# A change to a kernel

A Trainium2 kernel in Tile. Each change is traced through the code before it is run; then its result is given, and at the end why.

## The inputs

From the reference program:

~~~python
kernel_name = 'mk_seq_preln_d4_jaxref_r8_3be235'
~~~

The reference program's inputs, by name, type and shape:

~~~text
L0_attn_x: float32 [2, 1024, 128]
L0_attn_ln_g: float32 [128]
L0_attn_ln_b: float32 [128]
L0_attn_W_in: float32 [128, 512]
L0_attn_conv_w: float32 [256, 4]
L0_attn_conv_b: float32 [256]
L0_attn_W_xp: float32 [256, 40]
L0_attn_W_dt: float32 [8, 256]
L0_attn_b_dt: float32 [256]
L0_attn_A_log: float32 [256, 16]
L0_attn_D_param: float32 [256]
L0_attn_W_out: float32 [256, 128]
L0_attn_res_scale: float32 [1]
L0_ffn_wg: float32 [32, 128]
L0_ffn_w1: float32 [32, 128, 128]
L0_ffn_w2: float32 [32, 128, 128]
L0_ffn_w3: float32 [32, 128, 128]
L0_ffn_sw1: float32 [128, 128]
L0_ffn_sw2: float32 [128, 128]
L0_ffn_sw3: float32 [128, 128]
L1_attn_wq: float32 [128, 128]
L1_attn_w_down: float32 [128, 64]
L1_attn_wk_up: float32 [64, 128]
L1_attn_wv_up: float32 [64, 128]
L1_attn_wo: float32 [128, 128]
L1_ffn_router_w: float32 [128, 8]
L1_ffn_router_b: float32 [8]
L1_ffn_w1: float32 [8, 128, 512]
L1_ffn_b1: float32 [8, 512]
L1_ffn_w2: float32 [8, 512, 128]
L1_ffn_b2: float32 [8, 128]
L1_ffn_ow1: float32 [128, 512]
L1_ffn_ob1: float32 [512]
L1_ffn_ow2: float32 [512, 128]
L1_ffn_ob2: float32 [128]
L2_attn_Wq: float32 [128, 128]
L2_attn_Wk: float32 [128, 128]
L2_attn_Wv: float32 [128, 128]
L2_attn_Wo: float32 [128, 128]
L2_ffn_weight: float32 [128, 128]
L2_ffn_alpha: float32 [1]
L2_ffn_bias: float32 [128]
L3_attn_qkv_w: float32 [128, 384]
L3_attn_qkv_b: float32 [384]
L3_attn_qn_scale: float32 [8]
L3_attn_qn_bias: float32 [8]
L3_attn_kn_scale: float32 [8]
L3_attn_kn_bias: float32 [8]
L3_attn_ttt_gate: float32 [128, 512]
L3_attn_ttt_val: float32 [128, 512]
L3_attn_ttt_proj: float32 [512, 128]
L3_attn_proj_w: float32 [128, 128]
L3_attn_proj_b: float32 [128]
L3_ffn_router_w: float32 [7, 128]
L3_ffn_w_gate: float32 [7, 128, 512]
L3_ffn_w_up: float32 [7, 128, 512]
L3_ffn_w_down: float32 [7, 512, 128]
L3_ffn_sw_gate: float32 [1, 128, 512]
L3_ffn_sw_up: float32 [1, 128, 512]
L3_ffn_sw_down: float32 [1, 512, 128]
~~~

## The kernel

This version passes the check below. Parts that the changes do not touch are left out, as marked.

~~~python
from contextlib import ExitStack
import numpy as np
import concourse.bass as bass
import concourse.tile as tile
from concourse import mybir
from concourse.ap import dram_disjoint_views
F32 = mybir.dt.float32
BF16 = mybir.dt.bfloat16
I32 = mybir.dt.int32
AF = mybir.ActivationFunctionType
ALU = mybir.AluOpType
AX = mybir.AxisListType
PSUM = bass.MemoryType.PSUM
DRAM = bass.MemoryType.DRAM
P = 128
N = 2048
NT = N // P
D = 128
B = 2
L = 1024
TPB = L // P
CH = 512
NCHUNK = N // CH
EPS = 1e-5
NEG = -1e30
_CONST_COLS = [
    ("ident", 128),
    ("upper", 128),
    ("bandq", 192),
    ("bandk", 192),
    ("rowq", 128),
# ... lines 32 to 37 stand in the diff
TAB = sum(w for _, w in _CONST_COLS[:-2])
def _constants():
    r = np.arange(P)
    parts = {}
    parts["ident"] = np.eye(P)
    parts["upper"] = (r[:, None] < r[None, :]).astype(np.float32)
    c = np.arange(192)
    for name, q, k in (("bandq", r[:, None], c[None, :] - 64), ("bandk", c[None, :], r[:, None])):
        parts[name] = np.where((k <= q) & (k >= q - 63), 0.0, NEG)
    page = np.arange(4)
    for name in ("rowq", "rowk"):
        parts[name] = np.zeros((P, P))
    parts["rowk"][0:3] = 1.0
    parts["rowq"][3:7] = (r[:, None] // 32 == page).T
    parts["rowk"][3:7] = np.where(r[:, None] // 32 > page, NEG, 0.0).T
    inv = 1.0 / 10000.0 ** (np.arange(0, 8, 2, dtype=np.float32) / 8)
    ang = np.outer(np.arange(L, dtype=np.float32), inv).astype(np.float32)
    parts["cos"] = np.tile(np.repeat(np.cos(ang).T, 2, 0), (16, 1))
# ... lines 56 to 61 stand in the diff
class Net:
    def __init__(self, ctx, tc, a, out):
        self.ctx, self.tc, self.nc, self.a, self.out = ctx, tc, tc.nc, a, out
        self.turn = 0
    def pool(self, ctx, name, bufs=1, **kw):
        return ctx.enter_context(self.tc.tile_pool(name=name, bufs=bufs, **kw))
    def psum(self, ctx, name, bufs=1):
        return self.pool(ctx, name, bufs, space=PSUM)
    def evac(self, out, in_):
        self.turn ^= 1
        if self.turn:
            self.nc.vector.tensor_copy(out, in_)
        else:
            self.nc.scalar.copy(out, in_)
    def mm(self, out, lhsT, rhs, start=True, stop=True):
        self.nc.tensor.matmul(out, lhsT, rhs, start=start, stop=stop)
    def tr(self, out, in_):
        n = in_.shape[0]
        self.nc.tensor.transpose(out, in_, self.ident[:n, :n])
    def row(self, pool, src, width, tag):
        t = pool.tile([P, width], F32, tag=tag, name=tag)
        self.nc.sync.dma_start(t, src.partition_broadcast(P))
        return t
    def ln_tiles(self, pool, tag):
        return (
            pool.tile([P, NT, 6], F32, tag=tag + "st", name=tag + "st"),
            pool.tile([P, NT, 2], F32, tag=tag + "mv", name=tag + "mv"),
            pool.tile([P, 2, NT], F32, tag=tag + "rs", name=tag + "rs"),
        )
    def ln_group(self, x, out, tiles, g):
        nc = self.nc
        st, mv, rstd = tiles
        s = slice(4 * g, 4 * g + 4)
        for i in range(4 * g, 4 * g + 4):
# ... lines 96 to 102 left out
        for i in range(4 * g, 4 * g + 4):
            if i % 2:
                nc.vector.tensor_scalar(
                    out[:, i, :], x[:, i, :], mv[:, i, 0:1], rstd[:, 0, i : i + 1],
                    ALU.subtract, ALU.mult,
                )
            else:
                nc.scalar.activation(
                    out[:, i, :], x[:, i, :], AF.Identity,
                    bias=rstd[:, 1, i : i + 1], scale=rstd[:, 0, i : i + 1],
                )
    def layernorm(self, x, out, pool, tag):
        tiles = self.ln_tiles(pool, tag)
        for g in range(NT // 4):
            self.ln_group(x, out, tiles, g)
    def transpose_tokens(self, src, dst, ps, tag="tp"):
        for g in range(NT // 4):
            t = ps.tile([P, CH], F32, tag=tag, name=tag)
            for j in range(4):
                self.tr(t[:, j * P : (j + 1) * P], src[:, 4 * g + j, :])
            self.evac(dst[:, g * CH : (g + 1) * CH], t)
    def softmax(self, src, out, G, pool):
        nc = self.nc
        mx = pool.tile([P, NT], F32, tag="smx", name="smx")
        nc.vector.tensor_reduce(mx, src, AX.X, ALU.max)
        nc.vector.tensor_tensor(out, src, mx.unsqueeze(2).to_broadcast([P, NT, G]), ALU.subtract)
        nc.scalar.activation(out, out, AF.Exp)
        nc.vector.tensor_reduce(mx, out, AX.X, ALU.add)
        nc.vector.reciprocal(mx, mx)
        nc.vector.tensor_tensor(out, out, mx.unsqueeze(2).to_broadcast([P, NT, G]), ALU.mult)
    def topk_mask(self, vals, k, G, seg, pool, tag):
        nc = self.nc
        m8 = pool.tile([P, NT, 8], F32, tag=tag + "m8", name=tag + "m8")
        for i in range(NT):
            nc.vector.max(m8[:, i, :], vals[:, i, :])
        thr = m8[:, :, k - 1 : k].to_broadcast([P, NT, G])
        sel = pool.tile([P, NT, G], F32, tag=tag + "sel", name=tag + "sel")
        eq = pool.tile([P, NT, G], F32, tag=f"tk_eq{G}", name="tk_eq")
        cum = pool.tile([P, NT, G], F32, tag=f"tk_cum{G}", name="tk_cum")
        need = pool.tile([P, NT], F32, tag="tk_need", name="tk_need")
        nc.vector.tensor_tensor(sel, vals, thr, ALU.is_gt)
        nc.vector.tensor_tensor(eq, vals, thr, ALU.is_equal)
        nc.vector.tensor_reduce(need, sel, AX.X, ALU.add)
        nc.vector.tensor_scalar(need, need, -1.0, float(k), ALU.mult, ALU.add)
        nc.vector.tensor_tensor_scan(
            cum.rearrange("p n g -> p (n g)"), seg.rearrange("p n g -> p (n g)"),
            eq.rearrange("p n g -> p (n g)"), 0.0, ALU.mult, ALU.add,
        )
        nc.vector.tensor_tensor(cum, cum, need.unsqueeze(2).to_broadcast([P, NT, G]), ALU.is_le)
        nc.vector.tensor_tensor(eq, eq, cum, ALU.mult)
        nc.vector.tensor_tensor(sel, sel, eq, ALU.add)
        return sel, m8
    def positions(self, sel, E, pool, ps):
        nc = self.nc
        flat = sel.rearrange("p n e -> p (n e)")
        inc = ps.tile([P, NT, E], F32, tag="pos_in", name="pos_in")
        tot = ps.tile([P, NT, E], F32, tag="pos_tot", name="pos_tot")
        self.mm(inc.rearrange("p n e -> p (n e)"), self.upper, flat)
        self.mm(tot.rearrange("p n e -> p (n e)"), self.ones, flat)
        pos = pool.tile([P, NT, E], F32, tag="pos", name="pos")
        nc.vector.memset(pos[:, 0, :], 0.0)
        for i in range(1, NT):
            nc.vector.tensor_tensor(pos[:, i, :], pos[:, i - 1, :], tot[:, i - 1, :], ALU.add)
        nc.vector.tensor_tensor(pos, pos, inc, ALU.add)
        return pos
    def segments(self, pool, G):
        seg = pool.tile([P, NT, G], F32, tag=f"seg{G}", name=f"seg{G}")
# ... lines 170 to 172 left out
    def slots(self, v, shape, none, pool, tag):
        nc = self.nc
        f = pool.tile(shape, F32, tag=tag + "f", name=tag + "f")
        i = pool.tile(shape, I32, tag=tag + "i", name=tag + "i")
        nc.vector.tensor_scalar(f, v, 0.0, float(none + 1), ALU.is_equal, ALU.mult)
# ... lines 178 to 180 left out
    def setup(self):
# ... lines 182 to 189 left out
        at = 0
        for n, w in _CONST_COLS[:-2]:
            setattr(self, n, tab[:, at : at + w])
            at += w
        self.eye = c.tile([P, P], BF16, tag="eye", name="eye")
        nc.vector.tensor_copy(self.eye, self.ident)
        self.ones = c.tile([P, P], F32, tag="ones", name="ones")
        nc.gpsimd.memset(self.ones, 1.0)
        self.zeros = c.tile([P, 2, D], F32, tag="zeros", name="zeros")
        nc.gpsimd.memset(self.zeros, 0.0)
# ... lines 200 to 202 left out
        self.dram = self.pool(self.ctx, "dram", space=DRAM)
        self.none = self.dram.tile([3, 4 * L], BF16, name="none", tag="none")
        nc.sync.dma_start(self.none.rearrange("r (p n) -> (r p) n", p=16), self.nought)
    def zero_rows(self, t, rows):
# ... lines 207 to 210 left out
        for s in range(0, n, step):
            w = min(step, n - s)
            nc.gpsimd.dma_start(
                v[:, s : s + w, :], self.zeros[:, 0:1, :].to_broadcast([P, w, D])
            )
    def big(self):
        return self.wbig.tile([P, 12288], F32, tag="wbig", name="wbig")
    def load_mamba(self, ctx):
# ... lines 219 to 227 left out
        for n, name in enumerate(("ln_g", "ln_b")):
            nc.scalar.dma_start(ln[:, n : n + 1], a["L0_attn_" + name].unsqueeze(1))
# ... lines 230 to 240 left out
        res = self.row(keep, a["L0_attn_res_scale"], 1, "res")
        return keep, w_in, ln, taps, conv, vecs, w_xp, w_dt, am, res, w_out
    def mamba(self, ctx, weights, later):
# ... lines 244 to 246 left out
        G = L // CH
        w_u = keep.tile([P, 4, P], F32, tag="w_u", name="w_u")
        nc.gpsimd.tensor_tensor(
            w_u, taps.rearrange("p e k -> p k e"), w_in[:, 0:P].unsqueeze(1).to_broadcast([P, 4, P]), ALU.mult
        )
        u2 = keep.tile([P, 2, N], F32, tag="u2", name="u2")
        zs = keep.tile([P, 2, N], F32, tag="zs", name="zs")
        dt = keep.tile([P, 2, N], F32, tag="dt", name="dt")
        dtuT = keep.tile([P, NT, 256], F32, tag="dtuT", name="dtuT")
        bT = keep.tile([P, NT, 2 * NS], F32, tag="bT", name="bT")
        cd = self.dram.tile([NS, N], F32, name="cd", tag="cd")
        with ExitStack() as ctx2:
            pa = self.pool(ctx2, "m_a", side="right")
            ps = self.psum(ctx2, "m_ps", bufs=4)
            ps2 = self.psum(ctx2, "m_ps2", bufs=2)
# ... lines 262 to 265 left out
            xd = pa.tile([NS, N], F32, tag="xd", name="xd")
# ... lines 267 to 271 left out
            def cols(b, g):
                return slice(b * L + g * CH, b * L + (g + 1) * CH)
# ... lines 274 to 276 left out
            def moments(g):
                s = slice(4 * g, 4 * g + 4)
# ... lines 279 to 295 left out
            def apply(g):
                for i in range(4 * g, 4 * g + 4):
# ... lines 298 to 301 left out
                    else:
                        nc.scalar.activation(
                            h2[:, i, :], x[:, i, :], AF.Identity,
                            bias=sca[:, 3, i : i + 1], scale=sca[:, 1, i : i + 1],
                        )
            with tc.manual_schedule(engines={mybir.EngineType.PE, mybir.EngineType.Activation}):
                moments(0)
                for g in range(1, NCHUNK):
                    moments(g)
                    apply(g - 1)
                apply(NCHUNK - 1)
# ... lines 313 to 316 left out
                for b in range(B):
                    for g in range(G):
                        t = ps.tile([P, CH], F32, tag="a", name="tp")
                        for j in range(4):
                            self.tr(t[:, j * P : (j + 1) * P], h2[:, b * TPB + 4 * g + j, :])
# ... lines 322 to 324 left out
                for b in range(B):
                    for g in range(G):
# ... lines 327 to 339 left out
                for hf in range(2):
                    self.tr(t[0:8, hf * P : (hf + 1) * P], w_xp[:, hf, 0:8])
# ... lines 342 to 346 left out
                for b in range(B):
                    for g in range(G):
# ... lines 349 to 353 left out
                        nc.scalar.activation(u2[:, 0, cols(b, g)], t, AF.Silu, bias=vecs[:, 0, 0:1])
                    nc.scalar.activation(u2[:, 1, b * L : (b + 1) * L], cv[:, b, :], AF.Silu)
                def steps(b, hf):
                    t = ps2.tile([P, L], F32, tag="dt", name="dt")
# ... lines 358 to 387 left out
                for b in range(B):
# ... lines 389 to 393 left out
                    tok = slice(b * L, (b + 1) * L)
# ... lines 395 to 397 left out
                for b, hf in both:
                    tok = slice(b * L, (b + 1) * L)
# ... lines 400 to 405 left out
                for b, hf in both:
                    tok = slice(b * L, (b + 1) * L)
# ... lines 408 to 421 left out
        with ExitStack() as ctx2:
# ... lines 423 to 429 left out
            def scale(k, half):
# ... lines 431 to 454 left out
            def carry(u):
# ... lines 456 to 458 left out
                hc = sc.tile([P, L], F32, tag="hc", name="hc", bufs=2)
                nc.gpsimd.tensor_tensor(hc, h, c, ALU.mult)
                carried[u] = hc
            def add(u):
# ... lines 463 to 465 left out
                hc = carried.pop(u)
# ... lines 467 to 469 left out
            def close(b, hf):
                tok = slice(b * L, (b + 1) * L)
# ... lines 472 to 476 left out
            def project(b):
                for g in range(G):
                    o = ps_b.tile([P, 4, D], F32, tag="b", name="o")
                    for i in range(4):
                        for hf in range(2):
                            at = b * L + (4 * g + i) * P
# ... lines 483 to 521 left out
    def moe0(self, wts):
        nc, a, x = self.nc, self.a, self.x
        E, CAP, K = 32, 320, 4
        w1, w3, w2 = wts[:, 0], wts[:, 1], wts[:, 2]
        with ExitStack() as ctx:
# ... lines 527 to 532 left out
            seg8, seg32 = self.segments(po, 8), self.segments(po, 32)
            xf = po.tile([P, NT, D], F32, tag="xf", name="xf")
            xfT = po.tile([P, N], F32, tag="xfT", name="xfT")
# ... lines 536 to 538 left out
            with ExitStack() as ctx2:
                pr = self.pool(ctx2, "e_r")
                ps1 = self.psum(ctx2, "e_ps1")
                ps2 = self.psum(ctx2, "e_ps2", bufs=2)
                t = ps2.tile([P, CH], F32, tag="tp", name="wgp")
# ... lines 544 to 563 left out
                sel, _ = self.topk_mask(mk, K, E, seg32, pr, "e")
                pos = self.positions(sel, E, pr, ps1)
# ... lines 566 to 579 left out
                v8 = pr.tile([P, NT, 8], F32, tag="v8", name="v8")
                for i in range(NT):
                    nc.vector.max(v8[:, i, :], pos[:, i, :])
                idx = self.slots(v8[:, :, 0:K], [P, NT, K], E * CAP, po, "sl")
                for k in range(K):
                    hit = pr.tile([P, NT, E], F32, tag="sco", name="hit")
# ... lines 586 to 590 left out
                views = dram_disjoint_views(self.xe0, NT * K)
                for i in range(NT):
                    for k in range(K):
                        nc.gpsimd.indirect_dma_start(
                            out=views[i * K + k],
                            out_offset=bass.IndirectOffsetOnAxis(ap=idx[:, i, k : k + 1], axis=0),
                            in_=xf[:, i, :],
                            in_offset=None,
                            bounds_check=E * CAP - 1,
                            oob_is_err=False,
                        )
            with ExitStack() as ctx2:
                wk = self.pool(ctx2, "e_k", bufs=2)
                ps_h = self.psum(ctx2, "e_psh", bufs=2)
                ps_o = self.psum(ctx2, "e_pso", bufs=2)
# ... lines 606 to 620 left out
                for pr_ in range(E // 2):
                    rows = slice(pr_ * 640, (pr_ + 1) * 640)
                    xe = wk.tile([P, 5, D], F32, tag="xe", name="xe", bufs=3)
                    nc.sync.dma_start(xe, self.xe0[rows, :].rearrange("(n p) d -> p n d", p=P))
                    xeT = wk.tile([P, 640], F32, tag="xeT", name="xeT")
                    ta = ps_o.tile([P, CH], F32, tag="o", name="ta")
# ... lines 627 to 632 left out
                    hT = wk.tile([P, 640], F32, tag="hT", name="hT")
# ... lines 634 to 651 left out
                    oe = wk.tile([P, 5, D], F32, tag="oe", name="oe", bufs=3)
# ... lines 653 to 655 left out
                for i in range(NT):
                    gt = wk.tile([P, K, D], F32, tag="gt", name="gt", bufs=3)
                    for k in range(K):
                        nc.gpsimd.indirect_dma_start(
                            out=gt[:, k, :],
                            out_offset=None,
                            in_=self.oe0,
                            in_offset=bass.IndirectOffsetOnAxis(ap=idx[:, i, k : k + 1], axis=0),
# ... lines 664 to 668 left out
    def attn1(self, load_next=None):
        nc, a, x, tc = self.nc, self.a, self.x, self.tc
        H, HD = 16, 8
        scale = float(1.0 / np.sqrt(np.float32(HD)))
        with ExitStack() as ctx:
# ... lines 674 to 699 left out
            with ExitStack() as ctx2:
# ... lines 701 to 707 left out
                wk = pl.tile([64, 2, D], F32, tag="wk", name="wk")
# ... lines 709 to 718 left out
                hT = pl.tile([P, N], F32, tag="hT", name="hT")
# ... lines 720 to 752 left out
            ps_o = self.psum(ctx, "a_o")
# ... lines 754 to 803 left out
            def attend(u, qc):
# ... lines 805 to 816 left out
                for kb in range(last + 1):
# ... lines 818 to 833 left out
                    if waiting is not None:
                        values(*waiting)
                    waiting = (kb, at, p)
# ... lines 837 to 847 left out
    def stacks(self, tag):
        return [
            [self.dram.tile([16 * r, L], BF16, name=f"{tag}{m}{b}", tag=f"{tag}{m}{b}") for m, r in (("q", 24), ("k", 40))]
# ... lines 851 to 864 left out
    def expand(self, u, sets, stacks):
        for dst, src in zip(sets[u % 3], stacks[u // 4]):
            v = src.rearrange("(h r) n -> r h n", h=16)[:, 4 * (u % 4) : 4 * (u % 4) + 4, :]
            for s in range(3):
                at = 0 if dst is sets[u % 3][0] else 8 * s
                self.nc.sync.dma_start(dst[24 * s : 24 * s + 24], v[at : at + 24])
    def interleave(self, M, A, maxima, attend, placed, expand, later):
# ... lines 872 to 879 left out
        while A:
# ... lines 881 to 893 left out
            elif can_a:
                if (u, part) not in ga:
                    ga[u, part] = attend(u, part)
                    ta = max(ta, ready[u, part])
# ... lines 898 to 913 left out
    def project1(self, o, wo, n, pw, ps):
        nc, x = self.nc, self.x
        st = {}
        def first():
# ... lines 918 to 920 left out
            th = t.rearrange("p g (j c) -> p (g j) c", j=4)
            rs = pw.tile([P, 16], F32, tag="rs", name="rs")
            nc.vector.reciprocal(rs, th[:, :, 8])
            st["os"] = pw.tile([P, 16, 8], F32, tag="os", name="os", bufs=3)
# ... lines 925 to 950 left out
    def moe1(self, wts):
        nc, a, x = self.nc, self.a, self.x
        E, CAP = 8, 160
        w1, w2 = wts
        with ExitStack() as ctx:
# ... lines 956 to 969 left out
            seg8 = self.segments(po, 8)
            xf = po.tile([P, NT, D], F32, tag="xf", name="xf")
            xfT = po.tile([P, N], F32, tag="xfT", name="xfT")
            vm = po.tile([P, NT], F32, tag="vm", name="vm")
            self.layernorm(x, xf, po, "l")
            with ExitStack() as ctx2:
                pr = self.pool(ctx2, "f_r")
                ps1 = self.psum(ctx2, "f_ps1")
                ps2 = self.psum(ctx2, "f_ps2", bufs=2)
# ... lines 979 to 985 left out
                sel, _ = self.topk_mask(pb, 1, E, seg8, pr, "e")
                pos = self.positions(sel, E, pr, ps1)
# ... lines 988 to 996 left out
                idx = self.slots(v1, [P, NT], E * CAP, po, "sl")
                nc.vector.tensor_scalar(vm, vm, -1.0, 1.0, ALU.mult, ALU.add)
                views = dram_disjoint_views(self.xe1, NT)
                for i in range(NT):
                    nc.gpsimd.indirect_dma_start(
                        out=views[i],
                        out_offset=bass.IndirectOffsetOnAxis(ap=idx[:, i : i + 1], axis=0),
                        in_=xf[:, i, :],
                        in_offset=None,
                        bounds_check=E * CAP - 1,
                        oob_is_err=False,
                    )
            wk = self.pool(ctx, "f_k", bufs=2)
            ps_h = self.psum(ctx, "f_psh", bufs=3)
            ps_o = self.psum(ctx, "f_pso", bufs=2)
            for g in range(NCHUNK):
                hT = wk.tile([P, 4, CH], F32, tag="hT", name="hT")
# ... lines 1014 to 1023 left out
                os_ = wk.tile([P, 4, D], F32, tag="os", name="os")
# ... lines 1025 to 1030 left out
            xe = wk.tile([P, 10, D], F32, tag="xe", name="xe", bufs=1)
            xeT = wk.tile([P, E * CAP], F32, tag="xeT", name="xeT", bufs=1)
# ... lines 1033 to 1039 left out
            for e in range(E):
                hT = wk.tile([P, 4, CAP], F32, tag="hTe", name="hTe")
# ... lines 1042 to 1051 left out
                oe = wk.tile([P, 2, D], F32, tag="oe", name="oe")
# ... lines 1053 to 1057 left out
            for i in range(NT):
                gt = wk.tile([P, D], F32, tag="gt", name="gt", bufs=4)
                nc.gpsimd.indirect_dma_start(
                    out=gt,
                    out_offset=None,
                    in_=self.oe1,
                    in_offset=bass.IndirectOffsetOnAxis(ap=idx[:, i : i + 1], axis=0),
                )
                nc.vector.tensor_tensor(x[:, i, :], x[:, i, :], gt, ALU.add)
    def attn2(self):
        nc, a, x, tc = self.nc, self.a, self.x, self.tc
        H, HD, KW = 16, 8, 192
        scale = float(1.0 / HD**0.5)
        with ExitStack() as ctx:
# ... lines 1072 to 1095 left out
            with ExitStack() as ctx2:
# ... lines 1097 to 1107 left out
                hT = pl.tile([P, N], F32, tag="hT", name="hT")
# ... lines 1109 to 1130 left out
            ps_o = self.psum(ctx, "b_o")
# ... lines 1132 to 1179 left out
            def attend(u, _):
# ... lines 1181 to 1183 left out
                def values(kb, p, before):
# ... lines 1185 to 1187 left out
                    for k in range(2):
# ... lines 1189 to 1194 left out
                        if kb + k:
                            q = p if k else before
                            at = (k ^ 1) * KW + P
# ... lines 1198 to 1207 left out
                for kb in range(0, TPB, 2):
                    p = pw.tile([P, 4, 2 * KW], F32, tag="p", name="p", bufs=4)
                    w = 2 * KW if kb < TPB - 2 else KW + P
                    for pr in (1, 0):
# ... lines 1212 to 1214 left out
                        for k in range(2):
                            k0 = (kb + k) * P
                            wk = min(KW, L - k0)
# ... lines 1218 to 1226 left out
                    if waiting is not None:
# ... lines 1228 to 1236 left out
    def ternary(self):
        nc, a, x = self.nc, self.a, self.x
        with ExitStack() as ctx:
            po = self.pool(ctx, "t_one")
            ps = self.psum(ctx, "t_ps", bufs=2)
            ps1 = self.psum(ctx, "t_ps1")
# ... lines 1243 to 1262 left out
            hT = po.tile([P, N], F32, tag="hT", name="hT")
            self.layernorm(x, h, po, "l")
            self.transpose_tokens(h, hT, ps)
            for g in range(4):
                s = slice(4 * g, 4 * g + 4)
                nc.gpsimd.tensor_tensor(
                    x[:, s, :], x[:, s, :], bias.unsqueeze(1).to_broadcast([P, 4, D]), ALU.add
                )
                t = ps.tile([P, 4, D], F32, tag="o", name="o")
                for j in range(4):
                    n = 4 * g + j
                    self.mm(t[:, j, :], hT[:, n * P : (n + 1) * P], wT)
                nc.vector.tensor_tensor(x[:, s, :], x[:, s, :], t, ALU.add)
    def newton_schulz(self, accs, grad_scale, pool, ps_a, ps, ps_s):
        nc = self.nc
        ca, cb, cc = 3.4445, -4.775, 2.0315
        W = 512
        R3 = range(3)
        if self.nsc is None:
# ... lines 1282 to 1292 left out
        def steps(am, rm, k):
            pm = [None] * 3
            for i in range(k):
# ... lines 1296 to 1301 left out
                if not last:
                    u = []
                    for n in R3:
                        t = ps.tile([P, P], F32, tag="big", name="U")
                        self.mm(t, am[n], q[n])
                        u.append(small("U", n))
# ... lines 1308 to 1314 left out
                for n in R3:
                    if i == 0:
                        pm[n] = small("P", n) if last else q[n]
                    else:
                        t = ps.tile([P, P], F32, tag="big", name="P")
# ... lines 1320 to 1327 left out
        for n, acc in enumerate(accs):
            g = pool.tile([P, W], F32, tag=f"X{n}", name=f"X{n}")
# ... lines 1330 to 1335 left out
        for n, g in enumerate(xs):
            t = ps.tile([P, W], F32, tag="big", name="xt")
            for c in range(4):
                self.tr(t[:, c * P : (c + 1) * P], g[:, c * P : (c + 1) * P])
            xt = pool.tile([P, 4, P], F32, tag=f"XT{n}", name="XT")
            self.evac(xt.rearrange("p c t -> p (c t)"), t)
# ... lines 1342 to 1348 left out
        self.mm(t[:, 0:3], self.ones, ss)
# ... lines 1350 to 1360 left out
        for n, g in enumerate(xs):
            t = ps.tile([P, W], F32, tag="big", name="xt")
# ... lines 1363 to 1366 left out
            if n == 1:
                nc.scalar.activation(v, t, AF.Copy, scale=nr[:, 0, n : n + 1])
# ... lines 1369 to 1376 left out
        for n, g in enumerate(xs):
            t = ps.tile([P, W], F32, tag="big", name="x")
            self.mm(t, pm[n], g)
            nc.scalar.activation(g, t, AF.Copy, scale=nr[:, 0, n : n + 1])
        pm = steps(am, rm, 2)
        out = []
        for n, g in enumerate(xs):
            t = ps.tile([P, W], F32, tag="big", name="x")
# ... lines 1385 to 1387 left out
    def ttt(self):
        nc, a, x = self.nc, self.a, self.x
        H, HD, W = 16, 8, 512
        LR, STEPS = 0.1, 2
        with ExitStack() as ctx:
# ... lines 1393 to 1395 left out
            qb = self.row(po, a["L3_attn_qkv_b"], 3 * D, "qb")
            nsb = po.tile([P, 2, HD], F32, tag="nsb", name="nsb")
            qsb = po.tile([P, 2], F32, tag="qsb", name="qsb")
            for k, name in enumerate(("scale", "bias")):
                nc.sync.dma_start(nsb[:, k, :], a[f"L3_attn_kn_{name}"].partition_broadcast(P))
                nc.sync.dma_start(
                    qsb[:, k : k + 1], a[f"L3_attn_qn_{name}"].partition_broadcast(H).unsqueeze(2)
# ... lines 1403 to 1412 left out
            pb = self.row(po, a["L3_attn_proj_b"], D, "pb")
            qkv = po.tile([P, NT, 3 * D], F32, tag="qkv", name="qkv")
            qT = po.tile([P, N], F32, tag="qT", name="qT")
            kT = po.tile([P, N], F32, tag="kT", name="kT")
            with ExitStack() as ctx2:
                pl = self.pool(ctx2, "l_l")
                pt = self.pool(ctx2, "l_lt", bufs=2)
                ps = self.psum(ctx2, "l_ps", bufs=3)
                t = ps.tile([P, W], F32, tag="tp", name="pj")
                for c in range(4):
                    self.tr(t[:, c * P : (c + 1) * P], proj[:, c, :])
# ... lines 1424 to 1426 left out
                for k, t in enumerate((sc, bi)):
                    nc.gpsimd.tensor_copy(
                        t.rearrange("p (h d) -> p h d", d=HD), nsb[:, k : k + 1, :].to_broadcast([P, H, HD])
                    )
                h = pl.tile([P, NT, D], F32, tag="h", name="h")
                hT = pl.tile([P, N], F32, tag="hT", name="hT")
                n2 = pl.tile([P, NT, 2 * H], F32, tag="n2", name="n2")
                self.layernorm(x, h, pl, "l")
                self.transpose_tokens(h, hT, ps)
                for g in range(NCHUNK):
                    tiles = range(4 * g, 4 * g + 4)
                    for i in tiles:
                        t = ps.tile([P, 3 * D], F32, tag="tp", name="qkv")
                        self.mm(t, hT[:, i * P : (i + 1) * P], qw)
# ... lines 1441 to 1443 left out
                        nc.vector.tensor_reduce(n2[:, i, :], sq, AX.X, ALU.add)
# ... lines 1445 to 1448 left out
                    for i in tiles:
                        qk = qkv[:, i, 0 : 2 * D].rearrange("p (h d) -> p h d", d=HD)
                        nc.vector.tensor_tensor(
                            qk, qk, n2[:, i, :].unsqueeze(2).to_broadcast([P, 2 * H, HD]), ALU.mult
# ... lines 1453 to 1457 left out
                for g in range(NCHUNK):
                    t = ps.tile([P, CH], F32, tag="tp", name="tq")
                    for j in range(4):
                        self.tr(t[:, j * P : (j + 1) * P], qkv[:, 4 * g + j, 0:D])
                    nc.scalar.activation(
                        qT[:, g * CH : (g + 1) * CH], t, AF.Identity, bias=qsb[:, 1:2], scale=qsb[:, 0:1]
                    )
            with ExitStack() as ctx2:
                ns = self.pool(ctx2, "l_ns")
                wk = self.pool(ctx2, "l_w", bufs=2)
                ps_a = self.psum(ctx2, "l_acc")
                ps = self.psum(ctx2, "l_big", bufs=4)
                ps_s = self.psum(ctx2, "l_sm")
                self.nsc = None
                for _ in range(STEPS):
                    acc = [ps_a.tile([P, W], F32, tag=f"acc{n}", name=f"acc{n}") for n in range(3)]
                    for i in range(NT):
                        tk = slice(i * P, (i + 1) * P)
                        kt = qkv[:, i, D : 2 * D]
                        G = ps.tile([P, W], F32, tag="big", name="G")
                        V = ps.tile([P, W], F32, tag="big", name="V")
                        self.mm(G, kT[:, tk], gate)
                        self.mm(V, kT[:, tk], val)
                        sg = wk.tile([P, W], F32, tag="sg", name="sg")
                        s = wk.tile([P, W], F32, tag="s", name="s")
                        vs = wk.tile([P, W], F32, tag="vs", name="vs")
                        hh = wk.tile([P, W], F32, tag="hh", name="hh")
                        sp = wk.tile([P, W], F32, tag="sp", name="sp")
                        nc.scalar.activation(sg, G, AF.Sigmoid)
                        nc.scalar.copy(vs, V)
                        nc.vector.tensor_tensor(s, G, sg, ALU.mult)
                        nc.vector.tensor_tensor(sp, G, s, ALU.subtract)
                        nc.vector.tensor_tensor(hh, s, vs, ALU.mult)
                        nc.vector.scalar_tensor_tensor(sp, sp, 1.0, sg, ALU.add, ALU.mult)
                        t = ps.tile([P, W], F32, tag="big", name="hT")
                        for c in range(4):
                            self.tr(t[:, c * P : (c + 1) * P], hh[:, c * P : (c + 1) * P])
                        hT = wk.tile([P, 4, P], F32, tag="hT", name="hT")
                        nc.scalar.copy(hT.rearrange("p c t -> p (c t)"), t)
                        t = ps_s.tile([P, P], F32, tag="sm", name="pred")
                        for c in range(4):
                            self.mm(t, hT[:, c, :], proj[:, c, :], start=c == 0, stop=c == 3)
                        dp = wk.tile([P, D], F32, tag="dp", name="dp")
                        nc.vector.tensor_tensor(dp, t, qkv[:, i, 2 * D :], ALU.subtract)
                        t = ps_s.tile([P, P], F32, tag="sm", name="dpT")
                        self.tr(t, dp)
                        dpT = wk.tile([P, P], F32, tag="dpT", name="dpT")
                        nc.scalar.copy(dpT, t)
                        dh = ps.tile([P, W], F32, tag="big", name="dh")
                        self.mm(dh, dpT, pjT)
                        dV = wk.tile([P, W], F32, tag="dV", name="dV")
                        dG = wk.tile([P, W], F32, tag="dG", name="dG")
# ... lines 1510 to 1516 left out
                    xs = self.newton_schulz(acc, 2.0 / (N * D), ns, ps_a, ps, ps_s)
                    for th, g in zip((gate, val, pjT), xs):
                        nc.vector.scalar_tensor_tensor(th, g, -LR, th, ALU.mult, ALU.add)
                    t = ps.tile([P, W], F32, tag="big", name="pj")
                    for c in range(4):
                        self.tr(t[:, c * P : (c + 1) * P], pjT[:, c * P : (c + 1) * P])
                    nc.vector.tensor_copy(proj.rearrange("p c d -> p (c d)"), t)
            with ExitStack() as ctx2:
                wk = self.pool(ctx2, "l_o", bufs=2)
                ps = self.psum(ctx2, "l_ops", bufs=2)
                for g in range(NCHUNK):
                    s = slice(g * CH, (g + 1) * CH)
                    o1 = ps.tile([P, CH], F32, tag="o1", name="o1")
                    for c in range(4):
                        G = ps.tile([P, CH], F32, tag="G", name="G")
                        V = ps.tile([P, CH], F32, tag="V", name="V")
                        self.mm(G, gate[:, c * P : (c + 1) * P], qT[:, s])
                        self.mm(V, val[:, c * P : (c + 1) * P], qT[:, s])
                        hq = wk.tile([P, CH], F32, tag="hq", name="hq")
                        nc.scalar.activation(hq, G, AF.Silu)
                        nc.vector.tensor_tensor(hq, hq, V, ALU.mult)
                        self.mm(o1, proj[:, c, :], hq, start=c == 0, stop=c == 3)
                    o1s = wk.tile([P, CH], F32, tag="o1s", name="o1s")
                    self.evac(o1s, o1)
                    t = ps.tile([P, 4, D], F32, tag="t", name="o")
                    for j in range(4):
                        self.mm(t[:, j, :], o1s[:, j * P : (j + 1) * P], pw)
                    ts_ = slice(4 * g, 4 * g + 4)
                    nc.gpsimd.tensor_tensor(
                        x[:, ts_, :], x[:, ts_, :], pb.unsqueeze(1).to_broadcast([P, 4, D]), ALU.add
                    )
                    nc.vector.tensor_tensor(x[:, ts_, :], x[:, ts_, :], t, ALU.add)
    def load_moe3(self):
        nc, a = self.nc, self.a
        v = self.big().rearrange("p (e k h) -> p e k h", e=8, k=3)
        for e in range(8):
            pre, at = ("L3_ffn_w_", e) if e < 7 else ("L3_ffn_sw_", 0)
            nc.sync.dma_start(v[:, e, 0, :], a[pre + "gate"][at])
            nc.sync.dma_start(v[:, e, 1, :], a[pre + "up"][at])
            nc.sync.dma_start(
# ... lines 1557 to 1630 stand in the diff
            mw = self.load_mamba(ctx) if 0 in stages else None
            w0 = self.load_moe0() if 1 in stages else None
            zero = self.zero_moe0 if 1 in stages else lambda: None
            if 0 in stages:
                self.mamba(ctx, mw, zero)
            else:
                zero()
        if 1 in stages:
            self.moe0(w0)
        load1 = self.load_moe1 if 3 in stages else None
        if 2 in stages:
            self.attn1(load1)
        elif load1:
            self.loaded = load1()
        if 3 in stages:
            self.moe1(self.loaded)
        w3 = self.load_moe3() if 7 in stages else None
        if 4 in stages:
            self.attn2()
        if 5 in stages:
            self.ternary()
        if 6 in stages:
            self.ttt()
        if 7 in stages:
            self.moe3(w3)
        ov = self.out.rearrange("b l d -> (b l) d").rearrange("(n p) d -> p n d", p=P)
        for g in range(4):
            self.nc.sync.dma_start(ov[:, 4 * g : 4 * g + 4, :], self.x[:, 4 * g : 4 * g + 4, :])
def program(tc, a, out, stages=tuple(range(8))):
    with ExitStack() as ctx:
        Net(ctx, tc, a, out).run(stages)
def kernel(**inputs):
    import concourse.bacc as _bacc
# ... lines 1664 to 1666 left out
    def give(name, v):
        v = np.ascontiguousarray(v)
# ... lines 1669 to 1680 left out
~~~

## The check

Each version is built for the chip and then run in the instruction-level simulator with its race detector on. The run must end, and the outputs must be finite and agree with the reference within bounds. A version can fail by a data race, a semaphore race, a deadlock, NaN or inf, wrong values, a read of memory that it has not written, or a refusal by the build. The simulator fills memory that was never written with NaN and refuses most reads of bytes that still belong to an earlier tile. Tile gives a tile its slot at its first write; tiles of one tag take their slots in the order in which the code first writes them, while other ready work may be reordered; a deadlock over slots is found when the kernel is built.

## Change 1, to the kernel above

~~~diff
--- before.py
+++ after.py
@@ -32,6 +32,10 @@
     ("rowk", 128),
     ("slot0", 32),
     ("slot1", 8),
+    ("own", 80),
+    ("tok", 16),
+    ("thr", 16),
+    ("tile", 38),
     ("cos", 1024),
     ("sin", 1024),
 ]
@@ -56,6 +60,10 @@
     parts["sin"] = np.tile(np.repeat(np.sin(ang).T, 2, 0) * np.tile([-1.0, 1.0], 4)[:, None], (16, 1))
     parts["slot0"] = np.broadcast_to(np.arange(32) * 320 + 1, (P, 32))
     parts["slot1"] = np.broadcast_to(np.arange(8) * 160 + 1, (P, 8))
+    parts["own"] = r[:, None] + 1 + P * np.arange(80)
+    parts["tok"] = r[:, None] + P * np.arange(NT)
+    parts["thr"] = np.broadcast_to(P * np.arange(NT), (P, NT))
+    parts["tile"] = np.broadcast_to(np.arange(38), (P, 38))
     return np.ascontiguousarray(
         np.concatenate([parts[n].astype(np.float32) for n, _ in _CONST_COLS], 1)
     )
@@ -1557,74 +1565,204 @@
                 v[:, e, 2, :].rearrange("p (c d) -> p c d", c=4),
                 a[pre + "down"][at].rearrange("(c p) d -> p c d", p=P),
             )
+        self.xe3 = self.dram.tile([38 * P, 134], F32, name="xe3", tag="xe3")
+        self.oe3 = self.dram.tile([2 * N, D], F32, name="oe3", tag="oe3")
+        xz = self.xe3.rearrange("(p m) d -> p m d", p=P)
+        zero = self.zeros.rearrange("p k d -> p (k d)")[:, 0:134].unsqueeze(1)
+        for s in range(0, 38, 19):
+            nc.gpsimd.dma_start(xz[:, s : s + 19, :], zero.to_broadcast([P, 19, 134]))
         return v
     def moe3(self, wts):
-        nc, a, x = self.nc, self.a, self.x
-        E = 7
+        nc, a, x, tc = self.nc, self.a, self.x, self.tc
+        E, TL = 7, 38
         with ExitStack() as ctx:
             po = self.pool(ctx, "g_one")
             rw = po.tile([E, D], F32, tag="rw", name="rw")
             nc.sync.dma_start(rw, a["L3_ffn_router_w"])
             rwT = po.tile([P, E], F32, tag="rwT", name="rwT")
             seg8 = self.segments(po, 8)
-            xf = po.tile([P, NT, D], F32, tag="xf", name="xf")
+            xf = po.tile([P, NT, 134], F32, tag="xf", name="xf")
             xfT = po.tile([P, N], F32, tag="xfT", name="xfT")
-            cw = po.tile([P, NT, 8], F32, tag="cw", name="cw")
-            self.layernorm(x, xf, po, "l")
+            off = po.tile([P, TL], I32, tag="off", name="off")
+            self.layernorm(x, xf[:, :, 0:D], po, "l")
             with ExitStack() as ctx2:
+                pr = self.pool(ctx2, "g_r")
                 ps1 = self.psum(ctx2, "g_ps1")
                 ps2 = self.psum(ctx2, "g_ps2", bufs=2)
                 t = ps2.tile([P, CH], F32, tag="tp", name="rwp")
                 self.tr(t[:, :E], rw)
                 nc.vector.tensor_copy(rwT, t[:, :E])
-                self.transpose_tokens(xf, xfT, ps2)
+                self.transpose_tokens(xf[:, :, 0:D], xfT, ps2)
                 lg = ps1.tile([P, NT, 8], F32, tag="lg", name="lg")
                 for i in range(NT):
                     self.mm(lg[:, i, 0:E], xfT[:, i * P : (i + 1) * P], rwT)
-                l8 = po.tile([P, NT, 8], F32, tag="l8", name="l8")
-                nc.vector.memset(l8, -3.0e38)
+                l8 = pr.tile([P, NT, 8], F32, tag="l8", name="l8")
+                nc.gpsimd.memset(l8, -3.0e38)
                 nc.vector.tensor_copy(l8[:, :, 0:E], lg[:, :, 0:E])
-                sel, m8 = self.topk_mask(l8, 2, 8, seg8, po, "e")
-                den = po.tile([P, NT], F32, tag="den", name="den")
+                sel, m8 = self.topk_mask(l8, 2, 8, seg8, pr, "e")
+                flat = sel.rearrange("p n e -> p (n e)")
+                inc = ps1.tile([P, NT, 8], F32, tag="inc", name="inc")
+                tot = ps1.tile([P, NT, 8], F32, tag="tot", name="tot")
+                self.mm(tot.rearrange("p n e -> p (n e)"), self.ones, flat)
+                self.mm(inc.rearrange("p n e -> p (n e)"), self.upper, flat)
+                cnt = pr.tile([P, 8], F32, tag="cnt", name="cnt")
+                tl = pr.tile([P, 8], F32, tag="tl", name="tl")
+                cum = pr.tile([P, 8], F32, tag="cum", name="cum")
+                big = pr.tile([P, 8, NT], F32, tag="big", name="big")
+                nc.vector.tensor_reduce(cnt, tot.rearrange("p n e -> p e n"), AX.X, ALU.add)
+                nc.vector.tensor_tensor(
+                    big, cnt.unsqueeze(2).to_broadcast([P, 8, NT]),
+                    self.thr.unsqueeze(1).to_broadcast([P, 8, NT]), ALU.is_gt,
+                )
+                nc.vector.tensor_reduce(tl, big, AX.X, ALU.add)
+                nc.vector.tensor_tensor_scan(cum, self.ones[:, 0:8], tl, 0.0, ALU.mult, ALU.add)
+                pos = pr.tile([P, NT, 8], F32, tag="pos", name="pos")
+                nc.vector.tensor_tensor(tl, cum, tl, ALU.subtract)
+                nc.vector.tensor_scalar(pos[:, 0, :], tl, float(P), 1.0, ALU.mult, ALU.add)
+                for i in range(1, NT):
+                    nc.vector.tensor_tensor(pos[:, i, :], pos[:, i - 1, :], tot[:, i - 1, :], ALU.add)
+                nc.vector.tensor_tensor(pos, pos, inc, ALU.add)
+                nc.vector.tensor_tensor(pos, pos, sel, ALU.mult)
+                v8 = pr.tile([P, NT, 8], F32, tag="v8", name="v8")
+                for i in range(NT):
+                    nc.vector.max(v8[:, i, :], pos[:, i, :])
+                idx = pr.tile([P, NT, 2], I32, tag="idx", name="idx")
+                idf = pr.tile([P, NT, 2], F32, tag="idf", name="idf")
+                nc.vector.tensor_scalar_add(idf, v8[:, :, 0:2], -1.0)
+                nc.vector.tensor_copy(idx, idf)
+                nc.gpsimd.tensor_copy(xf[:, :, D : D + 2], v8[:, :, 0:2])
+                nc.gpsimd.tensor_copy(xf[:, :, D + 4 : D + 5], self.tok.unsqueeze(2))
+                den = pr.tile([P, NT], F32, tag="den", name="den")
                 nc.vector.tensor_tensor(den, m8[:, :, 1], m8[:, :, 0], ALU.subtract)
                 nc.scalar.activation(den, den, AF.Exp)
                 nc.vector.tensor_scalar_add(den, den, 1.0)
                 nc.vector.reciprocal(den, den)
-                c7 = cw[:, :, 0:E]
+                cw = pr.tile([P, NT, 8], F32, tag="cw", name="cw")
+                nc.vector.tensor_tensor(cw, l8, m8[:, :, 0:1].to_broadcast([P, NT, 8]), ALU.subtract)
+                nc.scalar.activation(cw, cw, AF.Exp)
+                nc.vector.tensor_tensor(cw, cw, den.unsqueeze(2).to_broadcast([P, NT, 8]), ALU.mult)
+                hit = pr.tile([P, NT, 8], F32, tag="hit", name="hit")
+                for k in range(2):
+                    nc.vector.tensor_tensor(hit, pos, v8[:, :, k : k + 1].to_broadcast([P, NT, 8]), ALU.is_equal)
+                    nc.vector.tensor_tensor(hit, hit, cw, ALU.mult)
+                    nc.vector.tensor_reduce(xf[:, :, D + 2 + k], hit, AX.X, ALU.add)
+                views = dram_disjoint_views(self.xe3, NT * 2)
+                for i in range(NT):
+                    for k in range(2):
+                        nc.gpsimd.indirect_dma_start(
+                            out=views[i * 2 + k],
+                            out_offset=bass.IndirectOffsetOnAxis(ap=idx[:, i, k : k + 1], axis=0),
+                            in_=xf[:, i, :],
+                            in_offset=None,
+                            bounds_check=TL * P - 1,
+                            oob_is_err=False,
+                        )
+                ex = pr.tile([P, TL, E], F32, tag="ex", name="ex")
+                exs = pr.tile([P, TL], F32, tag="exs", name="exs")
                 nc.vector.tensor_tensor(
-                    c7, l8[:, :, 0:E], m8[:, :, 0:1].to_broadcast([P, NT, E]), ALU.subtract
+                    ex, self.tile.unsqueeze(2).to_broadcast([P, TL, E]),
+                    cum[:, 0:E].unsqueeze(1).to_broadcast([P, TL, E]), ALU.is_ge,
                 )
-                nc.scalar.activation(c7, c7, AF.Exp)
-                nc.vector.tensor_tensor(c7, c7, sel[:, :, 0:E], ALU.mult)
-                nc.vector.tensor_tensor(c7, c7, den.unsqueeze(2).to_broadcast([P, NT, E]), ALU.mult)
-                nc.vector.memset(cw[:, :, E : E + 1], 1.0)
+                nc.vector.tensor_reduce(exs, ex, AX.X, ALU.add)
+                nc.vector.tensor_scalar(exs, exs, float(E - 1), 1536.0, ALU.min, ALU.mult)
+                nc.vector.tensor_copy(off, exs)
             wk = self.pool(ctx, "g_w", bufs=2)
-            ps = self.psum(ctx, "g_ps", bufs=3)
+            ps = self.psum(ctx, "g_ps", bufs=2)
             ps_o = self.psum(ctx, "g_o", bufs=2)
             for g in range(NCHUNK):
                 s = slice(g * CH, (g + 1) * CH)
-                for e in range(E + 1):
-                    hT = wk.tile([P, 4, CH], F32, tag="hT", name="hT")
+                hT = wk.tile([P, 4, CH], F32, tag="hT", name="hT")
+                for c in range(4):
+                    hc = slice(c * P, (c + 1) * P)
+                    G = ps.tile([P, CH], F32, tag="G", name="G")
+                    U = ps.tile([P, CH], F32, tag="U", name="U")
+                    self.mm(G, wts[:, E, 0, hc], xfT[:, s])
+                    self.mm(U, wts[:, E, 1, hc], xfT[:, s])
+                    nc.scalar.activation(hT[:, c, :], G, AF.Silu)
+                    nc.vector.tensor_tensor(hT[:, c, :], hT[:, c, :], U, ALU.mult)
+                o = ps_o.tile([P, 4, D], F32, tag="o", name="o")
+                for j in range(4):
                     for c in range(4):
-                        hc = slice(c * P, (c + 1) * P)
-                        G = ps.tile([P, CH], F32, tag="G", name="G")
-                        U = ps.tile([P, CH], F32, tag="U", name="U")
-                        self.mm(G, wts[:, e, 0, hc], xfT[:, s])
-                        self.mm(U, wts[:, e, 1, hc], xfT[:, s])
-                        nc.scalar.activation(hT[:, c, :], G, AF.Silu)
-                        nc.vector.tensor_tensor(hT[:, c, :], hT[:, c, :], U, ALU.mult)
-                    o = ps_o.tile([P, 4, D], F32, tag="o", name="o")
-                    for j in range(4):
-                        for c in range(4):
-                            self.mm(
-                                o[:, j, :], hT[:, c, j * P : (j + 1) * P], wts[:, e, 2, c * P : (c + 1) * P],
-                                start=c == 0, stop=c == 3,
-                            )
-                    for j in range(4):
-                        i = 4 * g + j
-                        nc.vector.scalar_tensor_tensor(
-                            x[:, i, :], o[:, j, :], cw[:, i, e : e + 1], x[:, i, :], ALU.mult, ALU.add
+                        self.mm(
+                            o[:, j, :], hT[:, c, j * P : (j + 1) * P], wts[:, E, 2, c * P : (c + 1) * P],
+                            start=c == 0, stop=c == 3,
                         )
+                s = slice(4 * g, 4 * g + 4)
+                nc.vector.tensor_tensor(x[:, s, :], x[:, s, :], o, ALU.add)
+            flat = wts.rearrange("p e k h -> p (e k h)")
+            views = dram_disjoint_views(self.oe3, TL)
+            none = float(4 * N)
+            for q in range(0, TL, 4):
+                m = min(4, TL - q)
+                xe = wk.tile([P, 4, 134], F32, tag="xe", name="xe", bufs=3)
+                nc.sync.dma_start(
+                    xe[:, :m, :], self.xe3[q * P : (q + m) * P, :].rearrange("(n p) d -> p n d", p=P)
+                )
+                hit = wk.tile([P, 4, 2], F32, tag="hit", name="hit", bufs=3)
+                w = wk.tile([P, 4], F32, tag="w", name="w", bufs=3)
+                row = wk.tile([P, 4], F32, tag="row", name="row", bufs=3)
+                dst = wk.tile([P, 4], I32, tag="dst", name="dst", bufs=3)
+                tmp = wk.tile([P, 4, 2], F32, tag="tmp", name="tmp", bufs=3)
+                nc.vector.tensor_tensor(
+                    hit[:, :m], xe[:, :m, D : D + 2],
+                    self.own[:, q : q + m].unsqueeze(2).to_broadcast([P, m, 2]), ALU.is_equal,
+                )
+                nc.vector.tensor_tensor(tmp[:, :m], hit[:, :m], xe[:, :m, D + 2 : D + 4], ALU.mult)
+                nc.vector.tensor_tensor(w[:, :m], tmp[:, :m, 0], tmp[:, :m, 1], ALU.add)
+                nc.vector.scalar_tensor_tensor(
+                    row[:, :m], hit[:, :m, 1], float(N), xe[:, :m, D + 4], ALU.mult, ALU.add
+                )
+                nc.vector.tensor_tensor(tmp[:, :m, 0], hit[:, :m, 0], hit[:, :m, 1], ALU.add)
+                nc.vector.tensor_scalar(tmp[:, :m, 0], tmp[:, :m, 0], -none, none, ALU.mult, ALU.add)
+                nc.vector.tensor_tensor(row[:, :m], row[:, :m], tmp[:, :m, 0], ALU.add)
+                nc.vector.tensor_copy(dst[:, :m], row[:, :m])
+                t = ps_o.tile([P, CH], F32, tag="tp", name="ta", bufs=1)
+                for j in range(m):
+                    self.tr(t[:, j * P : (j + 1) * P], xe[:, j, 0:D])
+                xeT = wk.tile([P, CH], F32, tag="xeT", name="xeT")
+                self.evac(xeT[:, : m * P], t[:, : m * P])
+                for j in range(m):
+                    at = nc.values_load(
+                        off[0:1, q + j : q + j + 1], engines=[mybir.EngineType.PE], min_val=0, max_val=6 * 1536,
+                        skip_runtime_bounds_check_because="it is at most 6 times 1536 by the minimum above",
+                    )
+                    tok = xeT[:, j * P : (j + 1) * P]
+                    G = ps.tile([P, CH], F32, tag="G", name="G")
+                    U = ps.tile([P, CH], F32, tag="U", name="U")
+                    h = wk.tile([P, CH], F32, tag="h", name="h")
+                    hT = wk.tile([P, CH], F32, tag="hTe", name="hTe")
+                    self.mm(G, tok, flat[:, bass.ds(at, CH)])
+                    self.mm(U, tok, flat[:, bass.ds(at + CH, CH)])
+                    nc.scalar.activation(h, G, AF.Silu)
+                    nc.vector.tensor_tensor(h, h, U, ALU.mult)
+                    t = ps_o.tile([P, CH], F32, tag="tp", name="th", bufs=1)
+                    for c in range(4):
+                        self.tr(t[:, c * P : (c + 1) * P], h[:, c * P : (c + 1) * P])
+                    self.evac(hT, t)
+                    o = ps_o.tile([P, D], F32, tag="oe", name="oe", bufs=1)
+                    for c in range(4):
+                        self.mm(
+                            o, hT[:, c * P : (c + 1) * P], flat[:, bass.ds(at + (2 * CH + c * P), P)],
+                            start=c == 0, stop=c == 3,
+                        )
+                    os_ = wk.tile([P, D], F32, tag="os", name="os", bufs=4)
+                    nc.scalar.activation(os_, o, AF.Copy, scale=w[:, j : j + 1])
+                    nc.gpsimd.indirect_dma_start(
+                        out=views[q + j],
+                        out_offset=bass.IndirectOffsetOnAxis(ap=dst[:, j : j + 1], axis=0),
+                        in_=os_,
+                        in_offset=None,
+                        bounds_check=2 * N - 1,
+                        oob_is_err=False,
+                    )
+            ov = self.oe3.rearrange("(k n p) d -> p k n d", k=2, p=P)
+            for g in range(NCHUNK):
+                s = slice(4 * g, 4 * g + 4)
+                r = wk.tile([P, 2, 4, D], F32, tag="r", name="r")
+                for k in range(2):
+                    nc.sync.dma_start(r[:, k], ov[:, k, s, :])
+                for k in range(2):
+                    nc.vector.tensor_tensor(x[:, s, :], x[:, s, :], r[:, k], ALU.add)
     def run(self, stages):
         self.setup()
         with ExitStack() as ctx:
~~~

### Trace

1. Hunks in order.
- `_CONST_COLS` and `_constants`: four new parts, `own` (80), `tok`, `thr` (16 each), `tile` (38), placed before `cos`/`sin`, so inside `TAB`.
- `load_moe3`: DRAM `xe3` [4864, 134], zeroed by two GpSimd DMAs, and `oe3` [4096, 128], not zeroed.
- `moe3` routing: `xf` widens to 134 columns; PSUM `inc`, `tot`; SBUF `pos`, `v8`, `idx`, `cw`, `off`; 32 scatters into `xe3`.
- `g_ps` goes from 3 to 2 bufs; the dense loop keeps expert `E` only.
- Expert loop: 38 tiles, `values_load`, `bass.ds` weights, PSUM tags `tp`, `oe`, scatters into `oe3`.
- Final loop: loads `oe3` into `r`, adds into `x`.

2. Constants. `setattr(self, n, tab[...])` runs over `_CONST_COLS[:-2]`, so the four names exist with the listed widths. `self.tile` is an attribute of `Net` and does not hide the module. `own` is read up to column 37 of 80. The load of `tab` is left out.

3. Zero fill. `zeros` flattened has 256 columns, 134 are taken. Slices 0:19 and 19:38 cover m = 38, and 128 × 38 = 4864 rows. Each destination element is named once.

4. PSUM. Routing: `lg`, `inc`, `tot` are 128 fp32 each, 3 banks, plus `tp` × 2 = 5. Expert phase: `G` × 2 + `U` × 2 + `o` × 2 + `tp` × 1 + `oe` × 1 = 8 banks, equal to the 8 available. Does `tp` with one buffer deadlock? "ta" is released by the evac into `xeT`, before "th" is written; each "th" is released by `self.evac(hT, t)`. Each release depends only on earlier work. No GpSimd instruction has a PSUM operand: `v8`, `tok`, `l8` are SBUF. Each VectorE instruction with `tot`, `inc`, `U` or `o` has one PSUM input.

5. Slot arithmetic. Counts sum to 4096. The tile count is Σceil(cnt/128) ≤ (4096 + 7 × 127)/128 = 38.9, so at most 38 = `TL`. `cnt > thr` over 0..1920 counts up to 16 tiles, enough for 2048 tokens. Example: cnt = 600, 500 gives `tl` = 5, 4, `cum` = 5, 9, then `tl` = 0, 5 and `pos[:, 0]` = 1, 641. Adding `tot` of earlier tiles and `inc` (strict upper, earlier tokens in the tile) gives slot + 1. After `* sel` two distinct positive values remain, so `v8[:, :, 0:2]` holds them and `idx` = slot ≤ 4863. `exs` for tile 4 is 0, for tile 5 is 1, for tile 37 is capped at 6; `off` ≤ 9216 and the last read ends at 9216 + 1024 + 384 + 128 = 10752 ≤ 12288.

6. Weights. `cw` column 7 is exp(-3e38 − max) = 0, finite. `hit` picks the column where `pos` equals `v8[k]`, so unselected columns drop out without the old `sel` product. The weight of the top pair matches the old `c7`.

7. Who writes each column of `xf` before the scatter reads `in_=xf[:, i, :]`, all 134 columns?
- 0..127: `self.layernorm(x, xf[:, :, 0:D], ...)`.
- 128, 129: `tensor_copy(xf[:, :, D : D + 2], v8[:, :, 0:2])`.
- 130, 131: `tensor_reduce(xf[:, :, D + 2 + k], ...)` for k = 0, 1.
- 132: `tensor_copy(xf[:, :, D + 4 : D + 5], self.tok.unsqueeze(2))`, one column.
- 133: `D + 5`. No line in `moe3` writes it, and there is no memset of `xf`.

The tile is new in pool `g_one`, and all of the new `moe3` is printed in the diff. `ln_group` writes only the `out` view it is given.

8. Following column 133. The first scatter, i = 0, k = 0, reads on each of 128 partitions elements 0..133 of the row, so bytes 532..535 are unwritten under the name `xf`. For i = 15 the byte offset is 15 × 536 + 532 = 8572. `g_one` opens after the pools of `ttt`, `ternary` and earlier stages have closed, so its space is very likely reused from tiles such as `qkv`, `qT`, `kT`. The simulator refuses most reads of bytes that still belong to an earlier tile. The gap recurs in all 16 rows. This read happens on every schedule.

9. The other branch. If those bytes had never been used, they would be NaN. Compute reads of `xe` are `0:D`, `D : D + 2`, `D + 2 : D + 4` and `D + 4`; none touches 133. Either way the DMA reads memory that this tile never wrote.

10. Expert loop indices. q = 0, 4, …, 36 with m = 4, and m = 2 at q = 36; every read is cut to `:m`. For a filled slot s, `own` = s + 1 equals exactly one of columns 128, 129; `row` = tok + 2048 × hit1 < 4096. For a zero row both hits are 0, `row` = 8192, beyond `bounds_check=2 * N - 1`, and is skipped. Each (k, token) pair has one slot, so all 4096 rows of `oe3` are written once and the indices within bounds are unique within each scatter, as the Trainium skill, "DMA: Bandwidth & Descriptors", requires. The final read `(k n p)` matches row = 2048k + 128n + p.

11. Ordering in DRAM. Zero fill, scatters through `dram_disjoint_views`, then a plain load of the parent follows Tile's access tracking; the views declare the scatters disjoint, which step 5 and step 10 show true. How the views link to the parent tile is not in the printed lines.

12. Register operands. `values_load` reads `off[0:1, ...]`, written whole by `tensor_copy(off, exs)`, in pool `po`, which stays open. The dynamic slice is always the moving operand of an fp32 matmul, 512 or 128 wide. Whether 38 loads on PE fit the register budget the Trainium skill does not say; a refusal at build is possible but not shown by any line.

13. SBUF. `g_w` per partition: `hT` 16 KiB, `xe` 6.3, `xeT`, `h`, `hTe` 4 each, `os` 2, `r` 8, about 45 KiB. With `g_one` near 18 KiB and `wbig` 48 KiB a buffer, this is far below the roughly 208 KiB usable in the Trainium skill, "SBUF — State Buffer". `tab` grows by 600 bytes.

14. Weighing. The arithmetic, the bank count and the DRAM coverage close. A build refusal over the register loads would come earlier but is only possible. The read of column 133 of `xf` by the first scatter is certain on every schedule, and those bytes most likely still belong to an earlier stage's tile. The forecast is a refused read of memory not written by this tile, at the first `indirect_dma_start` into `xe3`.

Verdict before the run: it reads memory that it has not written, or goes out of bounds (chance of passing: 14 in 100).

### Result

The version read memory that it had not written, or went out of bounds.

~~~text
RuntimeError: Attempt to read data for sbuf tensor xf_13441 (id: 1537) accessed memory that's potentially conflicting with
  - qb_10856 (line 90, 
~~~

## Trying a fix

Steps 7 and 8 found this: `xf_13441` is the 134-column tile whose column 133 has no writer; `qb_10856`, likely the bias row of `ttt`, owned some of its bytes earlier. The message is cut after `line 90,`. The repair can write `D + 5` before the scatters; no other printed tile shows the gap.

~~~diff
--- before.py
+++ after.py
@@ -1585,4 +1585,5 @@
             xfT = po.tile([P, N], F32, tag="xfT", name="xfT")
             off = po.tile([P, TL], I32, tag="off", name="off")
+            nc.vector.memset(xf[:, :, D + 5 : D + 6], 0.0)
             self.layernorm(x, xf[:, :, 0:D], po, "l")
             with ExitStack() as ctx2:
~~~

The memset writes column 133 of all 16 rows on all 128 partitions, so each scatter reads 134 written columns, and zero agrees with the fill of `xe3`. It needs no new space. What remains is code that the first fault may have hidden: the 38 register loads on PE, the dynamic weight slices, and the ordering of scatters and loads in `xe3` and `oe3`. The index arithmetic closes in steps 5 and 10, so a pass is likelier. Chance of passing: 77 in 100.

The patched version passed the check.

The run confirms that the build is accepted and that no later fault showed in this simulator run; the patched version was not run on a chip. The patch cures the fault: the scatters read a row with a writer for each column. It gives up no part of the change, but keeps a spare column that is still carried. Narrowing `xf`, `xe3`, its zero fill and `xe` to 133 columns is another place to mend.

## Why change 1 failed

The checker's rule decides the case: most reads of bytes that still belong to an earlier tile are refused, and a scatter with `in_=xf[:, i, :]` reads the whole row, used or not. Before the change `xf` had `D` columns, all written by the layernorm.

By the code only the checker objects. On a chip (not run) the stale word would be copied into column 133 of `xe3` and `xe`, and no compute line reads past `D + 4`. By the code the memset therefore changes no value of `x`; it gives the bytes that the scatters read a writer.

The trace in hindsight. Steps 7 and 8 decided it, and hold. Step 8's reuse of earlier space was an inference, since addresses are not printed; the run bears it out with a tile that was not among the examples named. That the reader is the first scatter, as step 14 forecast, is likely but not named by the message.

The pass of the patched version settles the doubt in step 12 and the bank count of step 4: the build accepts the 38 `values_load` calls and the 8 banks. The patched version keeps the slot arithmetic and the views, so the pass supports steps 5, 10 and 11 in the simulator only. Steps 2, 11 and 13 rested in part on left-out lines; for step 13, the number of `wbig` buffers is not printed.

To carry over. When a tile is widened to carry extra columns and a DMA or another instruction reads its whole row, list the writer of every column up to the declared width; a spare column with no writer is still read.
